# A change to a kernel

A Trainium2 kernel in Tile. Each change is traced through the code before it is run; then its result is given, and at the end why.

## The inputs

From the reference program:

~~~python
kernel_name = 'mk_gps_d4_gnn_r8_0fbc34'
~~~

The reference program's inputs, by name, type and shape:

~~~text
x: float32 [1250, 512]
src: int32 [20000]
dst: int32 [20000]
L0_gnn_W: float32 [512, 512]
L0_gnn_b: float32 [512]
L0_mix_ln1_g: float32 [2, 512]
L0_mix_ln1_b: float32 [2, 512]
L0_mix_ln2_g: float32 [2, 512]
L0_mix_ln2_b: float32 [2, 512]
L0_mix_Wq: float32 [2, 512, 512]
L0_mix_bq: float32 [2, 512]
L0_mix_Wk: float32 [2, 512, 512]
L0_mix_bk: float32 [2, 512]
L0_mix_Wv: float32 [2, 512, 512]
L0_mix_bv: float32 [2, 512]
L0_mix_Wo: float32 [2, 512, 512]
L0_mix_bo: float32 [2, 512]
L0_mix_proj: float32 [2, 256, 64]
L0_mix_W1: float32 [2, 512, 2048]
L0_mix_b1: float32 [2, 2048]
L0_mix_W2: float32 [2, 2048, 512]
L0_mix_b2: float32 [2, 512]
L0_ffn_gate_w: float32 [8, 512]
L0_ffn_w1: float32 [8, 512, 128]
L0_ffn_b1: float32 [8, 128]
L0_ffn_w2: float32 [8, 128, 512]
L0_ffn_b2: float32 [8, 512]
L0_ffn_sw1: float32 [512, 512]
L0_ffn_sb1: float32 [512]
L0_ffn_sw2: float32 [512, 512]
L0_ffn_sb2: float32 [512]
L1_gnn_W_l: float32 [512, 512]
L1_gnn_b_l: float32 [512]
L1_gnn_W_r: float32 [512, 512]
L1_gnn_gamma: float32 [512]
L1_gnn_beta: float32 [512]
L1_mix_norm_w: float32 [1, 1, 512]
L1_mix_w_qkv: float32 [512, 1536]
L1_mix_mem_kv: float32 [2, 8, 64, 8]
L1_mix_w_out: float32 [512, 512]
L1_mix_b_out: float32 [512]
L1_mix_out_norm_w: float32 [1, 1, 512]
L1_ffn_gw1: float32 [512, 256]
L1_ffn_gb1: float32 [256]
L1_ffn_gw2: float32 [256, 8]
L1_ffn_gb2: float32 [8]
L1_ffn_we1: float32 [8, 512, 1024]
L1_ffn_be1: float32 [8, 1024]
L1_ffn_we2: float32 [8, 1024, 512]
L1_ffn_be2: float32 [8, 512]
L2_gnn_W1: float32 [512, 512]
L2_gnn_b1: float32 [512]
L2_gnn_W2: float32 [512, 512]
L2_gnn_b2: float32 [512]
L2_mix_Wqkv: float32 [1536, 512]
L2_mix_Wout: float32 [512, 512]
L2_mix_bout: float32 [512]
L2_ffn_gate_w: float32 [512, 8]
L2_ffn_w1: float32 [8, 512, 256]
L2_ffn_w2: float32 [8, 256, 256]
L2_ffn_w3: float32 [8, 256, 512]
L2_ffn_n1: float32 [8, 256]
L2_ffn_n2: float32 [8, 256]
L3_gnn_W: float32 [512, 512]
L3_gnn_b: float32 [512]
L3_mix_W_v: float32 [512, 512]
L3_mix_W_theta: float32 [512, 512]
L3_ffn_gate_w: float32 [8, 512]
L3_ffn_w1: float32 [8, 512, 256]
L3_ffn_b1: float32 [8, 256]
L3_ffn_w2: float32 [8, 256, 512]
L3_ffn_b2: float32 [8, 512]
~~~

## The kernel

This version passes the check below. Parts that the changes do not touch are left out, as marked.

~~~python
from contextlib import ExitStack
import concourse.bass as bass
import concourse.tile as tile
from concourse import mybir
from concourse._compat import with_exitstack
from concourse.masks import make_identity
F32 = mybir.dt.float32
F16 = mybir.dt.float16
BF16 = mybir.dt.bfloat16
I32 = mybir.dt.int32
AF = mybir.ActivationFunctionType
OP = mybir.AluOpType
AX = mybir.AxisListType
T = 1250
D = 512
P = 128
NT, TP = 10, 125
NC = D // P
CH = [(0, 500), (500, 500), (1000, 250)]
H, C = 8, 64
E = 8
NB = 256
NE = 20000
EC = NE // TP
# ... lines 25 to 44 left out
def gps_d4_kernel(ctx: ExitStack, tc: tile.TileContext, a: dict, out: bass.AP):
# ... lines 46 to 50 left out
    wpool = ctx.enter_context(tc.tile_pool(name="wpool", bufs=3))
    dram = ctx.enter_context(tc.tile_pool(name="dram", bufs=1, space=bass.MemoryType.DRAM))
    psum = ctx.enter_context(tc.tile_pool(name="psum", bufs=8, space=bass.MemoryType.PSUM))
    x = None
    AT = None
# ... lines 56 to 106 left out
    def copy(o, i):
        turn[0] += 1
        if turn[0] % 2:
            nc.vector.tensor_copy(o, i)
        else:
            nc.scalar.copy(o, i)
    def bank():
        return psum.tile([P, 512], F32, tag="ps", name="ps")
    def load_w(src, n=D, engine=None):
        k = src.shape[0] // P
        w = wpool.tile([P, NC, D], F32, tag="w", name="w")
        (engine or nc.sync).dma_start(w[:, :k, :n], src.rearrange("(c p) n -> p c n", p=P))
        return w
    def row_bc(src, n=D):
        r = S.small.tile([P, D], F32, tag="row", name="row")
        nc.sync.dma_start(r[:, :n], bass.AP(tensor=src.tensor, offset=src.offset, ap=[[0, P], [1, n]]))
# ... lines 123 to 127 left out
    def tok(t):
        return slice(t * TP, (t + 1) * TP)
    def fea(c):
        return slice(c * P, (c + 1) * P)
    def mm(o, pairs):
        n = len(pairs)
        for i, (l, r) in enumerate(pairs):
            nc.tensor.matmul(o, l, r, start=(i == 0), stop=(i == n - 1))
    def transposed(src):
        ps = bank()
        for c in range(NC):
            nc.tensor.transpose(ps[:, tok(c)], src[:, fea(c)], ident[:TP, :TP])
        return ps[:, :NC * TP].rearrange("p (c t) -> p c t", t=TP)
    def ln_stats(src):
        st = S.small.tile([TP, NT, 6], F32, tag="st", name="st")
        mv = S.small.tile([TP, NT, 2], F32, tag="mv", name="mv")
        for t in range(NT):
            nc.vector.bn_stats(st[:, t, :], src[:, t, :])
# ... lines 146 to 150 left out
    def ln_tile(o, src, mv, rstd, t):
        nc.vector.tensor_scalar(o, src[:, t, :], mv[:, t, 0:1], rstd[:, t:t + 1],
                                op0=OP.subtract, op1=OP.mult)
    def ln_one(o, src, t, between=lambda: None):
        st = S.small.tile([TP, 6], F32, tag="st1", name="st1", bufs=4)
        nc.vector.bn_stats(st, src[:, t, :])
# ... lines 157 to 161 left out
        nc.vector.tensor_scalar(o, src[:, t, :], mv[:, 0:1], mv[:, 2:3], op0=OP.subtract, op1=OP.mult)
        return mv
    def ln_both(pool):
        xn = nat(pool, "xn")
        xnT = trn(pool, "xnT")
        mv, rstd = ln_stats(x)
        for t in range(NT):
            ln_tile(xn[:, t, :], x, mv, rstd, t)
            copy(xnT[:, :, tok(t)], transposed(xn[:, t, :]))
        return xn, xnT
    def ln_T(pool, src=None, gb=None):
        src = x if src is None else src
        xT = trn(pool, "xnT")
        mv, rstd = ln_stats(src)
        for t in range(NT):
            z = S.small.tile([TP, D], F32, tag="z", name="z")
            ln_tile(z, src, mv, rstd, t)
            ps = transposed(z)
            if gb is None:
                copy(xT[:, :, tok(t)], ps)
# ... lines 182 to 184 left out
    def ln_rows(pool, rows, then):
        xT = trn(pool, "xnT")
        for t in range(NT):
# ... lines 188 to 194 left out
            nc.vector.tensor_scalar(z, x[:, t, :], mv[:, 0:1], mv[:, 2:3], op0=OP.subtract, op1=OP.mult)
            move(nc.sync, rows[tok(t), :], z)
            nc.scalar.copy(xT[:, :, tok(t)], transposed(z))
            then(xT, t)
        return xT
    def add_row(dst, row, engine=None):
        for t in range(NT):
            (engine or nc.gpsimd).tensor_tensor(dst[:, t, :], dst[:, t, :], row[:TP, :], op=OP.add)
    def add_to(dst, ps):
        nc.vector.tensor_tensor(dst, ps, dst, op=OP.add)
# ... lines 205 to 208 left out
    def top2(sc):
        r = []
        for i in range(2):
# ... lines 212 to 216 left out
            first = S.small.tile([TP, NT], F32, tag="first", name="first")
            nc.vector.tensor_reduce(first, eq, AX.X, OP.max)
            oh = S.small.tile([TP, NT, E], F32, tag=f"oh{i}", name=f"oh{i}")
            nc.vector.tensor_tensor(oh, rev, bc(first, E), op=OP.is_equal)
            r += [m, oh]
            if i == 0:
                rest = S.small.tile([TP, NT, E], F32, tag="rest", name="rest")
                nc.vector.scalar_tensor_tensor(rest, oh, -3e38, sc, op0=OP.mult, op1=OP.add)
                sc = rest
        return r
    def softmax8(lg):
# ... lines 228 to 230 left out
        nc.vector.tensor_tensor(s, lg, bc(m, E), op=OP.subtract)
# ... lines 232 to 236 left out
    def choice_weights(m1, m2, soft):
        w1 = S.small.tile([TP, NT], F32, tag="w1", name="w1")
        w2 = S.small.tile([TP, NT], F32, tag="w2", name="w2")
        if soft:
            nc.vector.tensor_tensor(w2, m2, m1, op=OP.subtract)
# ... lines 242 to 253 left out
    def place(tmp, n_, m1, oh1, m2, oh2, soft=True, aside=lambda n: None):
# ... lines 255 to 263 left out
        ps = bank()
# ... lines 265 to 269 left out
        aside(3)
# ... lines 271 to 286 left out
        v.tensor_tensor(q[:, 0, :], end[:, 1, :], n[:, 1, :], op=OP.subtract)
        v.tensor_scalar(q[:, 0, :], q[:, 0, :], 2.0 * SL, None, op0=OP.mult)
        v.tensor_scalar(q[:, 1, :], n[:, 1, :], 2.0 * SL, None, op0=OP.mult)
        v.tensor_tensor(q[:, 2, :], end[:, 0, :], n[:, 0, :], op=OP.subtract)
# ... lines 291 to 297 left out
        slot = sm("r_slot", [TP, NT, E])
        v.tensor_tensor(slot, rank[:, :NT, :], q_(0), op=OP.add)
        v.tensor_tensor(slot, slot, single, op=OP.add)
# ... lines 301 to 320 left out
        ps = bank()
# ... lines 322 to 343 left out
        def weights():
            rest = sm("r_rest", [TP, 2, NT])
            v.tensor_copy(rest[:, 0, :], w1)
            v.tensor_copy(rest[:, 1, :], w2)
            piece = sm("r_piece", [TP, 3, 2, NT], BF16)
            for k in range(3):
                v.tensor_copy(piece[:, k], rest)
                if k < 2:
                    v.tensor_tensor(rest, rest, piece[:, k], op=OP.subtract)
# ... lines 353 to 362 left out
    class Experts:
        def __init__(self, pool, rows, idx, exi, weights, rare, ahead=2, bufs=6):
# ... lines 365 to 385 left out
        def start(self):
            for _ in range(self.ahead):
                self.fetch()
        def each(self, first, last):
            for n in range(first, last):
# ... lines 391 to 400 left out
    def by_feature(pool, xg):
        xgT = pool.tile([P, NC, 2 * SL], F32, tag="xgT", name="xgT", bufs=2)
        for j, g in enumerate(xg):
# ... lines 404 to 408 left out
    def put(pool, ps, i, scale, bias=None):
        y = pool.tile([SL, D], F32, tag="y", name="y", bufs=3)
        if bias is None:
            nc.scalar.mul(y, ps, scale)
        else:
            nc.vector.tensor_tensor(y, ps, bias, op=OP.add)
            nc.scalar.mul(y, y, scale)
        nc.scalar.dma_start(yd[i * SL:(i + 1) * SL, :], y)
    yd = dram.tile([NTI * SL, D], F32, name="yd")
    slots = [const.tile([TP, 2 * NT], I32, name=f"slots{n}") for n in range(4)]
    def arrive(pool, n, t, k):
# ... lines 420 to 422 left out
        tc.keep_in_program_order(nc.vector.tensor_tensor(x[:, t, :], x[:, t, :], y, op=OP.add))
    def arrive_normed(n, place, use):
        with tc.tile_pool(name="came", bufs=1) as pool:
# ... lines 426 to 430 left out
    class Gate:
# ... lines 432 to 434 left out
        def tile(self, xT, t):
            at = t % 4
            if at == 0:
                self.ps = bank()
            mm(self.ps[:E, tok(at)], [(self.gw[:, c, :], xT[:, c, tok(t)]) for c in range(self.kc)])
            if at == 3 or t == NT - 1:
                o = (t - at) * TP
                nc.vector.tensor_copy(self.T[:, o:o + (at + 1) * TP], self.ps[:E, :(at + 1) * TP])
        def logits(self):
            ps = bank()
            for t in range(NT):
                nc.tensor.transpose(ps[:TP, t * E:(t + 1) * E], self.T[:, tok(t)], ident[:E, :E])
# ... lines 447 to 449 left out
    def load_gate(src):
        k = src.shape[0] // P
        g = S.small.tile([P, NC, E], F32, tag="gw", name="gw")
        nc.sync.dma_start(g[:, :k, :], src.rearrange("(c p) e -> p c e", p=P))
        return g
    def expert_row(pool, src, e):
        r = pool.tile([P, D], F32, tag="erow", name="erow", bufs=3)
        nc.sync.dma_start(r, src[bass.ds(e, 1), :].to_broadcast([P, D]))
# ... lines 458 to 477 left out
    EG = 10
    NEG = EC // EG
    adj = dram.tile([T * T + P, 1], F32, name="adj")
    class Graph:
        def __init__(self, pool, first, x):
            self.pool = pool
            self.next = 0
            nc.vector.tensor_scalar(first, x[:, 7:, :].rearrange("p t d -> p (t d)")[:, :T], 3e38, 0.0,
                                    op0=OP.is_gt, op1=OP.is_lt)
            for t in range(NT):
                move(nc.gpsimd, adj[t * TP * T:(t + 1) * TP * T, :].rearrange("(p d) o -> p (d o)", d=T), first)
            nc.gpsimd.dma_start(adj[T * T:T * T + TP, :], first[:, 0:1])
            n = RARE * SL // 8
            for k in range(8):
                r = (NTI - RARE) * SL + k * n
                nc.gpsimd.dma_start(yd[r:r + n, :], first[:n, :D])
            self.count = pool.tile([TP, EC], F32, name="count")
            self.cell = pool.tile([TP, EC], I32, name="cell")
        def start(self, z):
            pool = self.pool
            with tc.tile_pool(name="edges", bufs=1) as ep:
                half = EC // 2
                ei = ep.tile([half, 2, 2, TP], I32, name="ei")
                for k, n in enumerate(("src", "dst")):
# ... lines 502 to 505 left out
                self.keys = dram.tile([EC, TP], F32, name="keys")
                nc.sync.dma_start(self.keys.rearrange("(p c) e -> p (c e)", c=2), kf.rearrange("p c e -> p (c e)"))
# ... lines 508 to 517 left out
            nc.vector.tensor_scalar(self.off, self.key, self.waste, None, op0=OP.subtract)
# ... lines 519 to 524 left out
        def add(self):
# ... lines 526 to 530 left out
            row = pool.tile([TP, EG, TP], F32, tag="keyrow", name="keyrow", bufs=2)
            at = slice(g * EG, (g + 1) * EG)
            k = self.keys[at, :]
            row_in = bass.AP(tensor=k.tensor, offset=k.offset, ap=[[0, TP], [1, EG * TP]])
            move(nc.sync, row.rearrange("p j e -> p (j e)"), row_in)
            n = self.count[:, at]
            for j in range(EG):
                same = pool.tile([TP, TP], F32, tag="same", name="same", bufs=2)
                nc.vector.scalar_tensor_tensor(same, row[:, j, :], self.key[:, g * EG + j:g * EG + j + 1], self.mask,
                                               op0=OP.is_equal, op1=OP.mult, accum_out=n[:, j:j + 1])
            m = pool.tile([TP, EG], F32, tag="first", name="first", bufs=2)
# ... lines 542 to 546 left out
        def fetch(self, pool):
            nonlocal AT, inv_in
            ap = ctx.enter_context(tc.tile_pool(name="adjacency", bufs=1, side="right"))
            AT = ap.tile([TP, NT, T], BF16, name="AT")
            inv_in = ap.tile([P, T], F32, name="inv_in")
            self.into = pool.tile([TP, T], F32, name="into")
            for t in range(NT):
                at = pool.tile([TP, T], F32, tag="at", name="at", bufs=2)
                move(nc.gpsimd, at, adj[t * TP * T:(t + 1) * TP * T, :].rearrange("(p d) o -> p (d o)", d=T))
                nc.vector.tensor_copy(AT[:, t, :], at)
                nc.vector.tensor_reduce(degO[:, t:t + 1], at, AX.X, OP.add)
                if t == 0:
                    nc.gpsimd.tensor_copy(self.into, at)
                else:
                    nc.gpsimd.tensor_tensor(self.into, self.into, at, op=OP.add)
        def degrees(self):
            most = S.small.tile([TP, 1], F32, tag="most", name="most")
            nc.vector.tensor_reduce(most, degO, AX.X, OP.max)
            ps = bank()
            nc.tensor.transpose(ps[:1, :TP], most, ident[:TP, :TP])
            one = S.small.tile([1, 1], F32, tag="one", name="one")
            nc.vector.tensor_reduce(one, ps[:1, :TP], AX.X, OP.max)
            nc.vector.tensor_scalar(heavy, one, 256.0, None, op0=OP.is_gt)
            ps = bank()
            for d in range(NT):
                mm(ps[:TP, d:d + 1], [(self.into[:, tok(d)], ones[:TP, 0:1])])
            nc.vector.tensor_copy(degI, ps[:TP, :NT])
            for c0, cn in CH:
                ps = bank()
                mm(ps[:, :cn], [(ones[:TP, :], self.into[:, c0:c0 + cn])])
                nc.vector.tensor_scalar(inv_in[:, c0:c0 + cn], ps[:, :cn], 1.0, None, op0=OP.max)
            nc.vector.reciprocal(inv_in, inv_in)
    def inv_sqrt_deg(deg):
        r = S.small.tile([TP, NT], F32, tag="dis", name="dis")
# ... lines 581 to 592 stand in the diff
        return ps[:TP, :]
    def gather_T(f, c0, cn, rows):
        ps = bank()
        mm(ps[:, :cn], [(rows[:, s, k, fea(f)], AT[:, s, c0:c0 + cn]) for s in range(NT) for k in range(3)])
        return ps[:, :cn]
    def over(rows, by_node, use):
# ... lines 599 to 607 stand in the diff
                                          .rearrange("(p d) o -> p (d o)", d=T)[:, c0:c0 + cn])
                        lo = pool.tile([TP, 500], BF16, tag="lo", name="lo", bufs=2)
                        nc.vector.tensor_tensor(lo[:, :cn], at[:, :cn], AT[:, s, c0:c0 + cn], op=OP.subtract)
                        for k in range(3):
                            flags = dict(start=(s == 0 and k == 0), stop=(s == NT - 1 and k == 2))
                            if by_node:
                                for (_, o), b in zip(ds, ps):
                                    nc.tensor.matmul(b[:TP, :], lo[:, o:o + TP], rows[:, s, k, :], **flags)
                            else:
                                for f, b in enumerate(ps):
                                    nc.tensor.matmul(b[:, :cn], rows[:, s, k, fea(f)], lo[:, :cn], **flags)
                    if by_node:
                        for (d, _), b in zip(ds, ps):
                            use(d, b[:TP, :])
                    else:
                        for f, b in enumerate(ps):
                            use(f, c0, cn, b[:, :cn])
    soon = {}
    def gained(xT, t, ps, gb):
        g, b, k = gb
        for c in range(NC):
            if c % 2:
                nc.scalar.activation(xT[:, c, tok(t)], ps[:, c, :], AF.Identity, bias=col(b, k + c), scale=col(g, k + c))
            else:
                nc.vector.tensor_scalar(xT[:, c, tok(t)], ps[:, c, :], col(g, k + c), col(b, k + c),
                                        op0=OP.mult, op1=OP.add)
    def l0_front(pool, x0, xn, hs):
        w = load_w(a["L0_gnn_W"])
        b = row_bc(a["L0_gnn_b"])
        bo = row_bc(a["L0_mix_bo"][0])
        yT = trn(pool, "xnT")
        before = None
        for t in range(NT + 1):
            if t < NT:
                mv = ln_one(xn[:, t, :], x0, t)
                r = S.small.tile([TP, 2], F32, tag="r2", name="r2", bufs=4)
                nc.vector.tensor_tensor(r[:, 0:1], mv[:, 2:3], mv[:, 2:3], op=OP.mult)
                nc.scalar.activation(r[:, 1:2], mv[:, 1:2], AF.Sqrt, bias=eps5[:TP], scale=r[:, 0:1])
                nc.vector.reciprocal(r[:, 1:2], r[:, 1:2])
                z = S.small.tile([TP, D], F32, tag="z", name="z")
                nc.vector.tensor_scalar(z, xn[:, t, :], r[:, 1:2], None, op0=OP.mult)
                xnT = S.small.tile([P, NC, TP], F32, tag="xnTt", name="xnTt")
                nc.scalar.copy(xnT, transposed(xn[:, t, :]))
                gained(yT, t, transposed(z), ("L0_mix_ln1_g", "L0_mix_ln1_b", 0))
                nc.gpsimd.tensor_tensor(xn[:, t, :], xn[:, t, :], bo[:TP, :], op=OP.add)
            if before is not None:
                u, m = before
                ps = bank()
                mm(ps[:TP, :], [(m[:, c, :], w[:, c, :]) for c in range(NC)])
                nc.vector.tensor_tensor(hs[:, u, :], ps[:TP, :], b[:TP, :], op=OP.add)
            before = t, xnT
        return yT, z
# ... lines 660 to 671 stand in the diff
            nc.vector.tensor_tensor(x[:, t, :], x[:, t, :], u, op=OP.add)
            nc.gpsimd.tensor_tensor(x[:, t, :], x[:, t, :], xn[:, t, :], op=OP.add)
    NORM = 64.0 ** -0.25
    RATIO = 256.0 ** -0.5
    def l0_attention(pool, i, xm, yT=None, aside=lambda: None):
        if yT is None:
            yT = ln_T(pool, xm, ("L0_mix_ln1_g", "L0_mix_ln1_b", 4 * i))
            add_row(xm, row_bc(a["L0_mix_bo"][i]), nc.vector)
        pj = S.small.tile([P, NB], F32, tag="pj", name="pj", bufs=1)
        nc.sync.dma_start(pj[0:C, :], a["L0_mix_proj"][i])
        nc.sync.dma_start(pj[C:P, :], a["L0_mix_proj"][i])
        cx = pool.tile([P, H, 2, C + 1], F32, tag="cx", name="cx")
        def proj_T(w, c, c0, cn, o, b):
            ps = bank()
            mm(ps[:, :cn], [(w[:, k, fea(c)], yT[:, k, c0:c0 + cn]) for k in range(NC)])
            nc.vector.tensor_scalar(o, ps[:, :cn], col(b, 4 * i + c), NORM, op0=OP.add, op1=OP.mult)
        with tc.tile_pool(name=f"kv{i}", bufs=1) as kp:
            v = kp.tile([TP, NT, H, C + 1], F32, tag="v", name="v")
            nc.vector.memset(v[:, :, :, C:C + 1], 1.0)
            wv = load_w(a["L0_mix_Wv"][i])
            bv = row_bc(a["L0_mix_bv"][i])
            wk = load_w(a["L0_mix_Wk"][i])
            tiny = S.small.tile([P, P], F32, tag="tiny", name="tiny", bufs=1)
            nc.vector.memset(tiny, 1e-4 * RATIO)
            floor = kp.tile([P, H, C + 1], F32, tag="floor", name="floor")
            def values():
                for t in range(NT):
                    ps = bank()
                    mm(ps[:TP, :], [(yT[:, c, tok(t)], wv[:, c, :]) for c in range(NC)])
                    nc.vector.tensor_tensor(v[:, t, :, 0:C], ps[:TP, :].rearrange("p (h c) -> p h c", c=C),
                                            bv[:TP, :].rearrange("p (h c) -> p h c", c=C), op=OP.add)
                ps = bank()
# ... lines 704 to 706 left out
            def keys(c):
                kT = kp.tile([P, T], F32, tag="kT", name="kT", bufs=2)
                for c0, cn in CH:
                    proj_T(wk, c, c0, cn, kT[:, c0:c0 + cn], "L0_mix_bk")
                half = S.small.tile([TP, NT, 2], F32, tag="half", name="half")
                ps = bank()
                for c0, cn in CH:
                    sq = kp.tile([P, 500], F32, tag="sq", name="sq", bufs=2)
                    nc.scalar.activation(sq[:, :cn], kT[:, c0:c0 + cn], AF.Square)
                    for t, o in tiles_of(c0, cn):
                        mm(ps[:TP, 2 * t:2 * t + 2], [(sq[:, o:o + TP], halves)])
                nc.vector.tensor_copy(half, ps[:TP, :2 * NT].rearrange("p (t h) -> p t h", h=2))
                return kT, half
            def dashes(kT, low, t0):
                ex = kp.tile([TP, 2, 2, NB], F32, tag="ex", name="ex", bufs=7)
                ps = [bank() for _ in range(2)]
                for u in range(2):
                    for j in range(2):
                        hp = slice(j * C, (j + 1) * C)
                        mm(ps[j][:TP, u * NB:(u + 1) * NB], [(kT[hp, tok(t0 + u)], pj[hp, :])])
# ... lines 727 to 733 left out
            def weighted(c, low, half):
# ... lines 735 to 748 left out
                for j in range(2):
                    nc.scalar.activation(f[:, j, :], f[:, j, :], AF.Exp, bias=ng[:, j:j + 1], scale=-1.0)
                    w = kp.tile([TP, NT, C + 1], F32, tag=f"vw{j}", name=f"vw{j}", bufs=2)
# ... lines 752 to 754 left out
            class Context:
                def __init__(self, c, vw, ex):
                    self.c, self.vw, self.ex = c, vw, ex
                    self.ps = [bank() for _ in range(2)]
# ... lines 759 to 764 left out
                def end(self):
                    for j in range(2):
                        ct = kp.tile([C + 1, NB], F32, tag="ct", name="ct", bufs=2)
                        nc.scalar.copy(ct, self.ps[j][:C + 1, :NB])
# ... lines 769 to 777 left out
            aside()
            kT, half = keys(0)
            for c in range(NC):
# ... lines 781 to 788 left out
                aside()
# ... lines 790 to 792 left out
                if c + 1 < NC:
                    kT, half = keys(c + 1)
# ... lines 795 to 798 left out
        with tc.tile_pool(name=f"q{i}", bufs=1) as qp:
            wq = load_w(a["L0_mix_Wq"][i])
            wo = load_w(a["L0_mix_Wo"][i])
# ... lines 802 to 823 left out
            def mixed(t, qf):
                qfT = qp.tile([P, H, 2, TP], F32, tag="qfT", name="qfT", bufs=2)
                for h in range(0, H, 2):
                    ps = bank()
                    for k in range(4):
                        nc.tensor.transpose(ps[:, tok(k)], qf[:, h + k // 2, (k % 2) * P:(k % 2 + 1) * P],
# ... lines 830 to 845 left out
                copy(oT, transposed(ov.rearrange("p h c -> p (h c)")))
                ps = bank()
                mm(ps[:TP, :], [(oT[:, c, :], wo[:, c, :]) for c in range(NC)])
                add_to(xm[:, t, :], ps[:TP, :])
            before = None
            for c0, cn in CH:
# ... lines 852 to 856 left out
                for t, o in tiles_of(c0, cn):
# ... lines 858 to 860 left out
                    aside()
                    before = t, qf
            mixed(*before)
    def l0_mlp(pool, i, xm):
        yT = ln_T(pool, xm, ("L0_mix_ln2_g", "L0_mix_ln2_b", 4 * i))
        add_row(xm, row_bc(a["L0_mix_b2"][i]), nc.vector)
        with tc.tile_pool(name=f"mlp{i}", bufs=1) as mp:
# ... lines 868 to 872 left out
    def layer0_mixers():
# ... lines 874 to 876 left out
        with tc.tile_pool(name="l0a", bufs=1) as pool:
            xn = nat(pool, "xn")
            hs = nat(pool, "hs")
            with tc.tile_pool(name="l0n", bufs=1) as lp:
# ... lines 881 to 884 left out
                yT, z = l0_front(pool, x0, xn, hs)
                graph.start(z)
            for i in range(2):
                if i == 0:
                    l0_attention(pool, i, xn, yT, graph.add)
                else:
                    l0_attention(pool, i, xn)
                if i == 0:
                    while graph.next < NEG:
                        graph.add()
                    l0_mlp(pool, i, xn)
                else:
                    gscope.close()
                    x = ctx.enter_context(tc.tile_pool(name="rows", bufs=1, side="right")).tile([TP, NT, D], F32, name="x")
                    with tc.tile_pool(name="fetch", bufs=1) as fp:
                        graph.fetch(fp)
                        load_x(nc.gpsimd, x)
                        l0_mlp(pool, i, xn)
                        graph.degrees()
            with tc.tile_pool(name="gnn", bufs=1) as gp:
                l0_gnn(gp, hs, xn)
# ... lines 906 to 915 left out
    def layer0_ffn():
        DF = 128
        rows = dram.tile([T, D], F32, name="rows0")
        with tc.tile_pool(name="l0o", bufs=1) as op:
            def weights(e, n):
                w1 = op.tile([P, NC, DF], F32, tag="w1", name="w1", bufs=4)
                nc.sync.dma_start(w1, a["L0_ffn_w1"][bass.ds(e, 1), :, :].rearrange("o (c p) f -> p (o c) f", p=P))
                b1 = op.tile([P, 1], F32, tag="b1", name="b1", bufs=4)
                nc.sync.dma_start(b1, a["cols"][:, bass.ds(e + COL["L0_ffn_b1"], 1)])
                w2 = op.tile([P, D], F32, tag="w2", name="w2", bufs=4)
                nc.sync.dma_start(w2, a["L0_ffn_w2"][bass.ds(e, 1), :, :].rearrange("o f h -> f (o h)"))
# ... lines 927 to 930 left out
            def shared():
                hs = {}
                def hidden(c0, cn):
                    hs[c0] = op.tile([P, NC, 500], F32, tag="shT", name="shT", bufs=2)
                    for f in range(NC):
                        ps = bank()
                        mm(ps[:, :cn], [(sw1[:, c, fea(f)], xT[:, c, c0:c0 + cn]) for c in range(NC)])
                        nc.scalar.activation(hs[c0][:, f, :cn], ps[:, :cn], AF.Relu, bias=col("L0_ffn_sb1", f))
                        yield
                def output(c0, cn):
                    for t, o in tiles_of(c0, cn):
                        ps = bank()
                        mm(ps[:TP, :], [(hs[c0][:, k, o:o + TP], sw2[:, k, :]) for k in range(NC)])
# ... lines 944 to 948 left out
            def pieces(n):
                for _ in range(n):
                    next(shared, None)
            shared = shared()
            with tc.tile_pool(name="l0b", bufs=1) as pool:
                gate = Gate(pool, load_gate(a["L0_ffn_gate_w"]))
                for t in range(NT + 1):
                    if t < NT:
                        z = pool.tile([TP, D], F32, tag="z", name="z", bufs=5)
                        ln_one(z, x, t)
                        move(nc.sync, rows[tok(t), :], z)
                        nc.scalar.copy(xT[:, :, tok(t)], transposed(z))
# ... lines 961 to 964 left out
                idx, exi, slot_weights = place(pool, 3, m1, oh1, m2, oh2, soft=False, aside=pieces)
# ... lines 966 to 970 left out
            with tc.tile_pool(name="l0e", bufs=1) as pool:
                def use(_, loads):
                    for tiles, (w1, b1, w2, b2), xg in loads:
# ... lines 974 to 980 left out
                        for j, t in enumerate(tiles):
# ... lines 982 to 989 left out
    class LinearAttention:
# ... lines 991 to 993 left out
        def q_start(self, pool, t, wq):
            ps = bank()
            mm(ps[:TP, :], [(self.xT[:, c, tok(t)], wq[:, c, :]) for c in range(NC)])
# ... lines 997 to 1000 left out
            nc.vector.tensor_tensor(q, pv, bc(m, C), op=OP.subtract)
# ... lines 1002 to 1009 left out
        def q_end(self, pool, q):
            qT = pool.tile([P, NC, TP], F32, tag="qT", name="qT", bufs=3)
            nc.scalar.copy(qT, transposed(q.rearrange("p h c -> p (h c)")))
# ... lines 1013 to 1022 left out
        def v_tile(self, v, t, wv):
            ps = bank()
            mm(ps[:TP, :], [(self.xT[:, c, tok(t)], wv[:, c, :]) for c in range(NC)])
            if self.rs is None:
                nc.scalar.copy(v[:, t, :], ps[:TP, :])
            else:
                nc.scalar.mul(v[:, t, :], ps[:TP, :], self.rs[:, t:t + 1])
        def v_mem(self):
# ... lines 1031 to 1036 left out
            nc.scalar.copy(self.mv, ps[:NMEM, :])
        def k_start(self, kp, c, wk, row):
            nk = T if self.mem is None else T + NMEM
            kT = kp.tile([P, T + NMEM], F32, tag="kT", name="kT", bufs=2)
            for c0, cn in CH:
                ps = bank()
                mm(ps[:, :cn], [(wk[:, k, fea(c)], self.xT[:, k, c0:c0 + cn]) for k in range(NC)])
                if row is None:
                    nc.scalar.copy(kT[:, c0:c0 + cn], ps[:, :cn])
                else:
                    nc.vector.tensor_tensor(kT[:, c0:c0 + cn], ps[:, :cn], row[:, c0:c0 + cn], op=OP.mult)
            if self.mem is not None:
                nc.sync.dma_start(kT[:, T:nk], self.mem[0][2 * c:2 * c + 2].rearrange("h c n -> (h c) n"))
            m = S.small.tile([P, 2], F32, tag="km", name="km")
            nc.vector.tensor_reduce(m[:, 0:1], kT[:, :nk], AX.X, OP.max, negate=True)
            nc.scalar.activation(kT[:, :nk], kT[:, :nk], AF.Exp, bias=m[:, 0:1], accum_out=m[:, 1:2])
            nc.vector.reciprocal(m[:, 1:2], m[:, 1:2])
            if self.scale != 1.0:
                nc.vector.tensor_scalar(m[:, 1:2], m[:, 1:2], self.scale, None, op0=OP.mult)
            return kT, m
        def k_end(self, kp, c, kT, m, v, wo):
            kn = kp.tile([TP, NT, P], F32, tag="kn", name="kn", bufs=1)
            for t0 in range(0, NT, 4):
                k = min(4, NT - t0)
                ps = bank()
                for j in range(k):
                    nc.tensor.transpose(ps[:TP, fea(j)], kT[:, tok(t0 + j)], ident)
                copy(kn[:, t0:t0 + k, :], ps[:TP, :k * P].rearrange("p (t d) -> p t d", d=P))
            pairs = [(v[:, t, fea(c)], kn[:, t, :]) for t in range(NT)]
            if self.mem is not None:
                ps = bank()
                nc.tensor.transpose(ps[:NMEM, :P], kT[:, T:T + NMEM], ident)
                km = S.small.tile([NMEM, P], F32, tag="kmn", name="kmn")
                copy(km, ps[:NMEM, :P])
                pairs.append((self.mv[:, fea(c)], km))
            ps = bank()
            mm(ps[:, :P], pairs)
            cb = S.small.tile([P, P], F32, tag="cb", name="cb")
            nc.vector.memset(cb, 0.0)
            for j in range(2):
                b = slice(j * C, (j + 1) * C)
                nc.vector.tensor_copy(cb[b, b], ps[b, b])
# ... lines 1079 to 1092 stand in the diff
            xn = nat(pool, "n1")
            xnT = trn(pool, "xnT")
            wv, wk, wo = soon["L1"]
            rs = S.small.tile([TP, NT], F32, tag="rs", name="rs", bufs=1)
            att = LinearAttention(pool, xnT, 64.0 ** -0.5, rs, a["L1_mix_mem_kv"])
            v = nat(pool, "n2")
            def turn(t, _, mv):
                n = S.small.tile([TP, 1], F32, tag="norm", name="norm", bufs=3)
                nc.scalar.activation(n, mv[:, 1:2], AF.Sqrt, scale=float(D))
                nc.vector.tensor_scalar(n, n, mv[:, 2:3], 1e-12, op0=OP.mult, op1=OP.max)
                nc.vector.reciprocal(rs[:, t:t + 1], n)
                nc.scalar.copy(xnT[:, :, tok(t)], transposed(xn[:, t, :]))
                if t:
                    att.v_tile(v, t - 1, wv)
            arrive_normed(3, lambda _, t: xn[:, t, :], turn)
            att.v_tile(v, NT - 1, wv)
            for t in range(NT):
                tc.keep_in_program_order(nc.gpsimd.tensor_tensor(x[:, t, :], x[:, t, :], xn[:, t, :], op=OP.add))
            nc.sync.dma_start(scales.rearrange("(t p) o -> p (t o)", p=TP), rs)
# ... lines 1112 to 1123 stand in the diff
            for f in range(NC):
                for c0, cn in CH:
                    nc.vector.tensor_tensor(mT[:, f, c0:c0 + cn], gather_T(f, c0, cn, rows), inv_in[:, c0:c0 + cn], op=OP.mult)
            def more(f, c0, cn, ps):
                nc.vector.tensor_tensor(ps, ps, inv_in[:, c0:c0 + cn], op=OP.mult)
                add_to(mT[:, f, c0:c0 + cn], ps)
            over(rows, False, more)
            hT = pool.tile([P, NC, T], F32, tag="n1", name="hT")
            for f in range(NC):
                st = S.small.tile([P, 5, 6], F32, tag="bst", name="bst")
                for c0, cn in CH:
                    ps = bank()
                    mm(ps[:, :cn], [(wr[:, c, fea(f)], xnT[:, c, c0:c0 + cn]) for c in range(NC)]
                       + [(wl[:, c, fea(f)], mT[:, c, c0:c0 + cn]) for c in range(NC)])
                    nc.scalar.activation(hT[:, f, c0:c0 + cn], ps[:, :cn], AF.Identity, bias=col("L1_gnn_b_l", f))
                    for k in range(c0 // 250, (c0 + cn) // 250):
                        nc.vector.bn_stats(st[:, k, :], hT[:, f, k * 250:(k + 1) * 250])
                mv = S.small.tile([P, 2], F32, tag="bmv", name="bmv")
                nc.vector.bn_aggr(mv, st.rearrange("p k s -> p (k s)"))
                g = S.small.tile([P, 2], F32, tag="bg", name="bg")
                nc.scalar.activation(g[:, 0:1], mv[:, 1:2], AF.Sqrt, bias=eps5)
                nc.vector.reciprocal(g[:, 0:1], g[:, 0:1])
                nc.vector.tensor_tensor(g[:, 0:1], g[:, 0:1], col("L1_gnn_gamma", f), op=OP.mult)
                nc.vector.tensor_tensor(g[:, 1:2], mv[:, 0:1], g[:, 0:1], op=OP.mult)
                nc.vector.tensor_tensor(g[:, 1:2], col("L1_gnn_beta", f), g[:, 1:2], op=OP.subtract)
                nc.scalar.activation(hT[:, f, :], hT[:, f, :], AF.Relu, bias=g[:, 1:2], scale=g[:, 0:1])
            b = row_bc(a["L1_mix_b_out"])
            ow = row_bc(a["L1_mix_out_norm_w"])
            nc.gpsimd.tensor_scalar(ow, ow, SQD, None, op0=OP.mult)
            def turned_back(t):
                ps = bank()
                for c in range(NC):
                    nc.tensor.transpose(ps[:TP, fea(c)], hT[:, c, tok(t)], ident)
# ... lines 1157 to 1169 left out
            with tc.tile_pool(name="l1o", bufs=1) as op:
                att.out(op, wq, use)
    def layer1_ffn():
        KH = 8
        rows = dram.tile([T, D], F32, name="rows1")
        with tc.tile_pool(name="l1o", bufs=1) as op:
            c0 = COL["L1_ffn_be1"]
            late = []
            def weights(e, n):
                pools = [wpool] * 3 + [op] if n % 2 == 0 and n < experts.often else [late[0]] * 4
                w = [p.tile([P, NC, D], F32, tag="w", name="w", bufs={wpool: 3, op: 1}.get(p, 4)) for p in pools]
                for u in range(2):
                    nc.sync.dma_start(w[u], a["L1_ffn_we1"][bass.ds(e, 1), :, u * D:(u + 1) * D]
                                      .rearrange("o (c p) h -> p (o c) h", p=P))
                b1 = op.tile([P, KH], F32, tag="b1", name="b1", bufs=3)
                nc.sync.dma_start(b1, a["cols"][:, bass.ds(e * KH + c0, KH)])
                for u in range(2):
                    nc.sync.dma_start(w[2 + u], a["L1_ffn_we2"][bass.ds(e, 1), u * D:(u + 1) * D, :]
                                      .rearrange("o (k p) d -> p (o k) d", p=P))
                return w[0:2], b1, w[2:4], expert_row(op, a["L1_ffn_be2"], e)
            with tc.tile_pool(name="l1b", bufs=1) as pool:
# ... lines 1191 to 1194 left out
                def then(xT, t):
                    for q0, cn in CH:
# ... lines 1197 to 1202 left out
                        for t, _ in tiles_of(q0, cn):
# ... lines 1204 to 1212 left out
            with tc.tile_pool(name="l1e", bufs=1) as pool:
                late.append(pool)
                def use(_, loads):
                    for tiles, (w1, b1, w2, b2), xg in loads:
                        xgT = by_feature(pool, xg)
                        ns = len(tiles) * SL
                        hT = [pool.tile([P, NC, 2 * SL], F32, tag=f"hT{u}", name=f"hT{u}", bufs=2) for u in range(2)]
                        for f in range(KH):
                            ps = bank()
                            mm(ps[:, :ns], [(w1[f // NC][:, c, fea(f % NC)], xgT[:, c, :ns]) for c in range(NC)])
                            nc.scalar.activation(hT[f // NC][:, f % NC, :ns], ps[:, :ns], AF.Gelu, bias=b1[:, f:f + 1])
                        for j, t in enumerate(tiles):
                            ps = bank()
                            mm(ps, [(hT[k // NC][:, k % NC, j * SL:(j + 1) * SL], w2[k // NC][:, k % NC, :]) for k in range(KH)])
                            put(pool, ps, t, wsl[:, t:t + 1], b2)
                def last():
                    soon["L2"] = [load_w(a["L2_mix_Wqkv"][:, k * D:(k + 1) * D]) for k in (2, 1)] + [load_w(a["L2_mix_Wout"])]
                experts.run(use, last)
    def layer2_mixers():
        with tc.tile_pool(name="l2x", bufs=1) as pool:
            xn = nat(pool, "n1")
            xnT = trn(pool, "xnT")
            wv, wk, wo = soon["L2"]
            att = LinearAttention(pool, xnT, 1.0)
            v = nat(pool, "n2")
            def turn(t, *_):
                nc.scalar.copy(xnT[:, :, tok(t)], transposed(xn[:, t, :]))
                if t:
                    att.v_tile(v, t - 1, wv)
            arrive_normed(0, lambda _, t: xn[:, t, :], turn)
            att.v_tile(v, NT - 1, wv)
            row = S.small.tile([P, D], F32, tag="bias", name="bias", bufs=1)
# ... lines 1245 to 1256 stand in the diff
                    nc.gpsimd.tensor_tensor(x[:, t, :], x[:, t, :], row[:TP, :], op=OP.add)
                att.out(op, wq, use)
            sT = pool.tile([P, NC, T], F32, tag="n2", name="sT")
            for f in range(NC):
                for c0, cn in CH:
                    nc.vector.tensor_tensor(sT[:, f, c0:c0 + cn], gather_T(f, c0, cn, rows), xnT[:, f, c0:c0 + cn], op=OP.add)
            over(rows, False, lambda f, c0, cn, ps: add_to(sT[:, f, c0:c0 + cn], ps))
            with tc.tile_pool(name="l2g", bufs=1) as gp:
                ffn_unit(gp, sT, w1, w2, AF.Relu, lambda f: col("L2_gnn_b1", f), plain_finish(x))
    def rsqrt(pool, v, tag):
        n = v.shape[-1]
        r = pool.tile([SL, n], F32, tag=tag, name=tag)
        h = pool.tile([SL, n], F32, tag=tag + "h", name=tag + "h")
        nc.vector.tensor_scalar(h.bitcast(I32), v.bitcast(I32), 1, None, op0=OP.logical_shift_right)
        nc.vector.tensor_scalar(r.bitcast(I32), h.bitcast(I32), -1.0, float(0x5f3759df), op0=OP.mult, op1=OP.add)
        for _ in range(3):
            nc.vector.tensor_tensor(h, r, r, op=OP.mult)
            nc.vector.tensor_tensor(h, h, v, op=OP.mult)
            nc.vector.tensor_scalar(h, h, -0.5, 1.5, op0=OP.mult, op1=OP.add)
            nc.vector.tensor_tensor(r, r, h, op=OP.mult)
        return r
    def layer2_ffn():
        DH = 256
        GT = 9
        rows = dram.tile([T, D], F32, name="rows2")
        with tc.tile_pool(name="l2o", bufs=1) as op:
            def cols_of(e, name, tag):
                n = op.tile([P, 2], F32, tag=tag, name=tag, bufs=4)
                nc.sync.dma_start(n, a["cols"][:, bass.ds(e * 2 + COL[name], 2)])
                return n
            class Half:
                def __init__(self):
# ... lines 1289 to 1295 left out
            def weights1(e, n):
                w1 = half1().rearrange("p (c n) -> p c n", c=NC)
                nc.sync.dma_start(w1, a["L2_ffn_w1"][bass.ds(e, 1), :, :].rearrange("o (c p) h -> p (o c) h", p=P))
                return w1
            with tc.tile_pool(name="l2b", bufs=1) as pool:
# ... lines 1301 to 1307 left out
            with tc.tile_pool(name="l2e", bufs=1) as pool:
# ... lines 1309 to 1320 left out
                class Group:
# ... lines 1322 to 1327 left out
                    def first(self, source):
# ... lines 1329 to 1331 left out
                        for _ in self.loads:
# ... lines 1333 to 1345 left out
                    def second(self):
# ... lines 1347 to 1349 left out
                        for i, (o, tiles) in zip(self.loads, self.at):
# ... lines 1351 to 1353 left out
                            nc.sync.dma_start(w2, a["L2_ffn_w2"][bass.ds(e, 1), :, :].rearrange("o (c p) h -> p (o c) h", p=P))
# ... lines 1355 to 1368 left out
                    def third(self):
                        for i, (o, tiles) in zip(self.loads, self.at):
# ... lines 1371 to 1373 left out
                            nc.sync.dma_start(w3, a["L2_ffn_w3"][bass.ds(e, 1), :, :].rearrange("o (c p) h -> p (o c) h", p=P))
# ... lines 1375 to 1380 left out
                            for j, t in enumerate(tiles):
# ... lines 1382 to 1384 left out
                def use(loads, source):
                    n = -(-len(loads) // 3)
                    g = [Group([experts.loads[k][0] for k in loads[i * n:(i + 1) * n]]) for i in range(3)]
                    g[0].first(source)
                    g[1].first(source)
                    g[0].second()
                    g[2].first(source)
# ... lines 1392 to 1397 left out
    def layer3_mixers():
        with tc.tile_pool(name="l3a", bufs=1) as pool:
            xnT, hs = trn(pool, "xnT"), nat(pool, "hs")
            dis = inv_sqrt_deg(degI)
            rows = pool.tile([TP, NT, 3, D], BF16, name="hs3")
            sums = [bank() for _ in range(NC)]
            w = []
            def product(t):
                ps = bank()
                mm(ps[:TP, :], [(xnT[:, c, tok(t)], w[0][:, c, :]) for c in range(NC)])
                nc.scalar.mul(hs[:, t, :], ps[:TP, :], dis[:, t:t + 1])
                thirds(pool, hs[:, t, :], rows[:, t])
            def turn(t, xn, _):
                if t == 0:
                    w.append(load_w(a["L3_gnn_W"], engine=nc.gpsimd))
                nc.scalar.copy(xnT[:, :, tok(t)], transposed(xn))
                for c in range(NC):
                    nc.tensor.matmul(sums[c][:, c * P:], xn[:, fea(c)], xn[:, c * P:],
# ... lines 1416 to 1418 left out
            arrive_normed(1, lambda pool, _: pool.tile([TP, D], F32, tag="xn", name="xn", bufs=3), turn)
# ... lines 1420 to 1424 left out
            for c in range(NC):
                copy(gram[:, c, c * P:], sums[c][:, c * P:])
            for c in range(1, NC):
# ... lines 1428 to 1430 left out
                copy(gram[:, c, :c * P], ps[:, :c * P])
            over(rows, True, lambda d, ps: add_to(hs[:, d, :], ps))
            def graph(t):
                ps = gather(t, rows)
                u = S.small.tile([TP, D], F32, tag="u", name="u")
                nc.vector.tensor_tensor(u, ps, hs[:, t, :], op=OP.add)
                nc.vector.scalar_tensor_tensor(u, u, dis[:, t:t + 1], b[:TP, :], op0=OP.mult, op1=OP.add)
# ... lines 1438 to 1442 left out
            for c in range(NC):
                ps = bank()
                mm(ps, [(gram[:, k, fea(c)], wv[:, k, :]) for k in range(NC)])
                copy(half[:, c, :], ps)
# ... lines 1447 to 1452 left out
            mean = S.small.tile([P, D], F32, tag="row", name="row")
            nc.scalar.copy(mean[:TP, :], ps[:TP, :])
            add_row(x, mean)
            graph(1)
            for c in range(NC):
                ps = bank()
                mm(ps, [(wt[:, k, fea(c)], half[:, k, :]) for k in range(NC)])
                nc.scalar.mul(kv[:, c, :], ps, 1.0 / (T * D ** 0.5))
            for t in range(NT):
# ... lines 1462 to 1464 left out
                mm(ps[:TP, :], [(xnT[:, c, tok(t)], kv[:, c, :]) for c in range(NC)])
                add_to(x[:, t, :], ps[:TP, :])
    def layer3_ffn():
        DF = 256
        rows = dram.tile([T, D], F32, name="rows3")
        with tc.tile_pool(name="l3o", bufs=1) as op:
            def weights(e, n):
# ... lines 1472 to 1475 left out
                nc.sync.dma_start(w1, a["L3_ffn_w1"][bass.ds(e, 1), :, :].rearrange("o (c p) f -> p (o c) f", p=P))
                nc.sync.dma_start(b1, a["cols"][:, bass.ds(e * 2 + COL["L3_ffn_b1"], 2)])
                nc.sync.dma_start(w2, a["L3_ffn_w2"][bass.ds(e, 1), :, :].rearrange("o (k p) d -> p (o k) d", p=P))
                return w1, b1, w2, expert_row(op, a["L3_ffn_b2"], e)
            with tc.tile_pool(name="l3b", bufs=1) as pool:
# ... lines 1481 to 1487 left out
            with tc.tile_pool(name="l3e", bufs=1) as pool:
                def use(_, loads):
                    for tiles, (w1, b1, w2, b2), xg in loads:
# ... lines 1491 to 1497 left out
                        for j, t in enumerate(tiles):
# ... lines 1499 to 1502 left out
            with tc.tile_pool(name="take", bufs=1) as pool:
                for t in range(NT):
                    for k in range(2):
                        arrive(pool, 2, t, k)
                    move(nc.sync, out[tok(t), :], x[:, t, :])
    for stage in (layer0_mixers, layer0_ffn, layer1_mixers, layer1_ffn,
                  layer2_mixers, layer2_ffn, layer3_mixers, layer3_ffn):
        with tc.tile_pool(name="small", bufs=2) as S.small:
# ... lines 1511 to 1513 left out
def _layout(inputs):
    import numpy as np
    given = {k: np.asarray(v) for k, v in inputs.items()}
    packed = {n for n, _ in COLS}
    arrays = {k: np.ascontiguousarray(v.T if k in _TURNED else v) for k, v in given.items() if k not in packed}
    arrays["L0_mix_proj"] = np.ascontiguousarray(given["L0_mix_proj"].transpose(0, 2, 1))
    arrays["cols"] = np.ascontiguousarray(
        np.concatenate([given[n].reshape(-1, P) for n, _ in COLS], axis=0).T)
# ... lines 1522 to 1538 left out
~~~

## The check

Each version is built for the chip and then run in the instruction-level simulator with its race detector on. The run must end, and the outputs must be finite and agree with the reference within bounds. A version can fail by a data race, a semaphore race, a deadlock, NaN or inf, wrong values, a read of memory that it has not written, or a refusal by the build. The simulator fills memory that was never written with NaN and refuses most reads of bytes that still belong to an earlier tile. Tile gives a tile its slot at its first write; tiles of one tag take their slots in the order in which the code first writes them, while other ready work may be reordered; a deadlock over slots is found when the kernel is built.

## Change 1, to the kernel above

~~~diff
--- before.py
+++ after.py
@@ -581,12 +581,13 @@
         nc.scalar.activation(r, deg, AF.Sqrt, bias=ones[:TP, 0:1])
         nc.vector.reciprocal(r, r)
         return r
-    def thirds(pool, src, o):
-        nc.scalar.copy(o[:, 0, :], src)
-        rest = pool.tile([TP, D], F32, tag="rest3", name="rest3")
-        nc.vector.tensor_tensor(rest, src, o[:, 0, :], op=OP.subtract)
-        nc.scalar.copy(o[:, 1, :], rest)
-        nc.vector.tensor_tensor(o[:, 2, :], rest, o[:, 1, :], op=OP.subtract)
+    def thirds(pool, src, o, bufs=1):
+        order = tc.keep_in_program_order
+        order(nc.scalar.copy(o[:, 0, :], src))
+        rest = pool.tile([TP, D], F32, tag="rest3", name="rest3", bufs=bufs)
+        order(nc.vector.tensor_tensor(rest, src, o[:, 0, :], op=OP.subtract))
+        order(nc.scalar.copy(o[:, 1, :], rest))
+        order(nc.vector.tensor_tensor(o[:, 2, :], rest, o[:, 1, :], op=OP.subtract))
     def gather(d, rows):
         ps = bank()
         mm(ps[:TP, :], [(AT[:, s, tok(d)], rows[:, s, k, :]) for s in range(NT) for k in range(3)])
@@ -599,9 +600,9 @@
         some = nc.values_load(heavy[0:1, 0:1], min_val=0, max_val=1)
         with tc.If(some > 0):
             with tc.tile_pool(name="over", bufs=1) as pool:
+                ps = [bank() for _ in range(4)]
                 for c0, cn in CH:
                     ds = tiles_of(c0, cn)
-                    ps = [bank() for _ in range(len(ds) if by_node else NC)]
                     for s in range(NT):
                         at = pool.tile([TP, 500], F32, tag="at", name="at", bufs=2)
                         nc.sync.dma_start(at[:, :cn], adj[s * TP * T:(s + 1) * TP * T, :]
@@ -660,12 +661,17 @@
     def l0_gnn(pool, hs, xn):
         dis = inv_sqrt_deg(degO)
         rows = pool.tile([TP, NT, 3, D], BF16, name="hs3")
-        for t in range(NT):
-            nc.scalar.mul(hs[:, t, :], hs[:, t, :], dis[:, t:t + 1])
-            thirds(pool, hs[:, t, :], rows[:, t])
+        first = [bank() for _ in range(4)]
+        for s in range(NT):
+            nc.scalar.mul(hs[:, s, :], hs[:, s, :], dis[:, s:s + 1])
+            thirds(pool, hs[:, s, :], rows[:, s], 3)
+            for d, ps in enumerate(first):
+                for k in range(3):
+                    nc.tensor.matmul(ps[:TP, :], AT[:, s, tok(d)], rows[:, s, k, :],
+                                     start=(s == 0 and k == 0), stop=(s == NT - 1 and k == 2))
         over(rows, True, lambda d, ps: add_to(hs[:, d, :], ps))
         for t in range(NT):
-            ps = gather(t, rows)
+            ps = first[t][:TP, :] if t < 4 else gather(t, rows)
             u = S.small.tile([TP, D], F32, tag="u", name="u")
             nc.vector.tensor_tensor(u, ps, hs[:, t, :], op=OP.add)
             nc.scalar.activation(u, u, AF.Relu, scale=dis[:, t:t + 1])
@@ -1079,14 +1085,17 @@
             ps = bank()
             mm(ps, [(cb, wo[:, c, :])])
             nc.scalar.mul(self.mix[:, c, :], ps, m[:, 1:2])
-        def keys(self, kp, wk, row, v, wo):
+        def keys(self, kp, wk, row, v, wo, aside):
             last = None
             for c in range(NC):
                 k = self.k_start(kp, c, wk, row)
+                aside()
                 if c:
                     self.k_end(kp, c - 1, *last, v, wo)
+                    aside()
                 last = k
             self.k_end(kp, NC - 1, *last, v, wo)
+            aside()
     def layer1_mixers():
         scales = dram.tile([T, 1], F32, name="scales")
         with tc.tile_pool(name="l1x", bufs=1) as pool:
@@ -1112,12 +1121,14 @@
             wr = load_w(a["L1_gnn_W_r"])
             att.v_mem()
             rows = pool.tile([TP, NT, 3, D], BF16, name="n3")
-            for t in range(NT):
-                thirds(pool, xn[:, t, :], rows[:, t])
+            left = iter(range(NT))
+            def aside():
+                for _, t in zip(range(2), left):
+                    thirds(pool, xn[:, t, :], rows[:, t])
             with tc.tile_pool(name="l1k", bufs=1) as kp:
                 row = kp.tile([P, T], F32, name="row")
                 nc.sync.dma_start(row, bass.AP(tensor=scales.tensor, offset=scales.offset, ap=[[0, P], [1, T]]))
-                att.keys(kp, wk, row, v, wo)
+                att.keys(kp, wk, row, v, wo, aside)
             wl = load_w(a["L1_gnn_W_l"])
             wq = normed_w(0, norm_gain())
             mT = pool.tile([P, NC, T], F32, tag="n2", name="mT")
@@ -1245,12 +1256,14 @@
             r1, r2 = row_bc(a["L2_mix_bout"]), row_bc(a["L2_gnn_b2"])
             nc.gpsimd.tensor_tensor(row, r1, r2, op=OP.add)
             rows = pool.tile([TP, NT, 3, D], BF16, name="n3")
-            for t in range(NT):
-                thirds(pool, xn[:, t, :], rows[:, t])
+            left = iter(range(NT))
+            def aside():
+                for _, t in zip(range(2), left):
+                    thirds(pool, xn[:, t, :], rows[:, t])
             wq = load_w(a["L2_mix_Wqkv"][:, :D])
             w1, w2 = load_w(a["L2_gnn_W1"]), load_w(a["L2_gnn_W2"])
             with tc.tile_pool(name="l2k", bufs=1) as kp:
-                att.keys(kp, wk, None, v, wo)
+                att.keys(kp, wk, None, v, wo, aside)
             with tc.tile_pool(name="l2o", bufs=1) as op:
                 def use(t, rows):
                     add_to(x[:, t, :], rows)
~~~

### Trace

1. Hunks in order.
- `thirds`: gains `bufs=1`, passed to tag "rest3"; its four instructions are wrapped in `tc.keep_in_program_order`.
- `over`: four "ps" banks are taken once before the `CH` loop, not once per chunk.
- `l0_gnn`: four new "ps" banks `first`; 120 matmuls into them inside the scale loop; `thirds(..., 3)`; tiles 0 to 3 read `first[t]` instead of `gather`.
- `keys`: new argument `aside`, called after each `k_start` and `k_end`.
- `layer1_mixers`, `layer2_mixers`: the `thirds` loop becomes `aside`, two tiles per call, writing `rows` ("n3") and "rest3" in the outer pool.

2. Does `aside` cover all ten tiles? In `keys`: c=0 gives one call, c=1,2,3 give two each, and the final `k_end` gives one: 8 calls. `zip(range(2), left)` draws from `range(2)` first, so on the third draw it stops without consuming an item of `left`. Call 1 takes t=0,1, call 3 takes t=4,5, call 5 takes t=8,9, and calls 6 to 8 find `left` empty. All of `rows[:, 0..9]` is written inside `keys`. The first reader, `gather_T(f, c0, cn, rows)`, follows `att.keys` in both layers.

3. Is `xn` intact when the delayed `thirds` reads it? In layer 1 `xn` has tag "n1", and the next tile of that tag is `hT`, first written after `over`. In layer 2 no other "n1" tile is printed. `k_start` and `k_end` write `kT`, `kn`, `m`, `km`, `cb` and `self.mix`, never `xn`. The values split are the same as before.

4. "rest3" buffers. Layers 1, 2 and 3 call `thirds` with `bufs=1`, matching those pools' own `bufs=1`. Each `rest` is last read by `o[:, 2, :] = rest - o[:, 1, :]` in the same call, so the next call's slot waits only on earlier instructions. In "gnn" the tag grows from 1 to 3 slots of 512 × 4 = 2048 bytes, 4 KiB more per partition. Pool sizes are partly left out, so the total cannot be formed.

5. Can the forced order form a cycle? The ordered instructions are scalar copy, vector subtract, scalar copy, vector subtract, each depending on the one before it in trace order. The other ordered instructions are the vector add in `arrive` and the gpsimd add in layer 1. Every added edge points from earlier to later traced code, so the edges alone make no cycle. The definition of `keep_in_program_order` is not printed.

6. The new matmuls. Output `ps[:TP, :]` is 125 × 512 fp32, one bank. Stationary `AT[:, s, tok(d)]` is bf16 [125, 125], moving `rows[:, s, k, :]` is bf16 [125, 512], so both contract over 125 partitions. Trip s=0: d=0, k=0 starts bank 0, k=1,2 add; d=1, k=0 starts bank 1. The Trainium skill, "PSUM — Partial Sum Buffer", states that a start clears the written-bits only of the bank holding the output, so the four open groups do not disturb each other. Trip s=5 adds only. Trip s=9, k=2 stops each group after 30 terms, the same set `gather(d, rows)` sums. `rows[:, s]` is written by `thirds` just above, and `AT` by `graph.fetch` earlier.

7. Does `over` alter what `first` summed? Its `use` writes `hs[:, d, :]` only; `rows` and `AT` are read. The loop afterwards adds `first[t][:TP, :]` to the updated `hs[:, t, :]`, as before.

8. Bank count in `l0_gnn`. The pool is `bufs=8`, one tag. `first` holds 4 slots from s=0 until the reads after the `If`. `over` now asks for exactly 4: 4 + 4 = 8. Does anything else hold a slot? The last banks of `graph.degrees` are read by `tensor_scalar(inv_in...)` with no dependence on the `If`, so they release. Lines 580 to 583 show `inv_sqrt_deg` using `activation` and `reciprocal` with no bank. Inside the `If` body no other `bank()` is called. Tag order is `first`, then the `over` banks, then `gather(4..9)`; the gather banks are first written after the `over` banks in code order and reuse slots freed by the end of the block or by `first[0..3]` being read. With the old per-chunk allocation the body would have asked for 4 + 4 + 2 tiles against 4 free slots; the hoist removes that demand. The count fits with no margin.

9. Bank count in the other calls. Layer 1 and 2: every `gather_T` bank is read at once by the `tensor_tensor` that calls it, so 8 slots are free or freeing. Layer 3: `sums` holds 4 banks, read by `copy(gram[:, c, c * P:], sums[c][:, c * P:])` before `over` in the code; even held, 4 + 4 = 8. Lines 1428 to 1430 are left out.

10. Reuse of the hoisted banks across chunks. By node: chunk (0,500) has 4 tiles, (500,500) has 4, (1000,250) has 2. `zip(ds, ps)` stops at 2 in the last chunk, so banks 2 and 3 are neither written nor read there. By feature, `enumerate(ps)` gives 4 = `NC`. Each chunk opens with `start=(s == 0 and k == 0)` on each bank it uses, which overwrites the earlier sum. The reads `b[:TP, :]` and `b[:, :cn]` cover exactly the written range, 250 columns in the last chunk. The next chunk's start matmul writes a tile that `use` read, and in `more` also wrote in place on the vector engine; these are accesses to one tile, for which Tile records the write-after-read and write-after-write edges. The same skill page says vector writes leave the bits alone, and the start flag makes their state irrelevant.

11. Neighbours on the engines. In `keys`, the scalar copies of `thirds` sit among `Exp` activations. The Trainium skill, "ScalarE: Activation LUTs", states copy is in every table set, so no function is missing. The vector subtracts take two SBUF inputs that both start at partition 0. `k_start` uses `accum_out` within one instruction, and its result `m[:, 1:2]` is a tracked tile. The removed loops carried no explicit waits.

12. Weighing. No step reached a fault. Coverage of `rows` is complete, accumulation flags are per bank, and reads match writes. The riskiest new access is `first` held across `tc.If` while the block needs four more banks; `ps = [bank() for _ in range(4)]` placed before the chunk loop closes it at exactly 8 of 8. A slot deadlock at build is the possible failure ranked first, then lack of space from the 4 KiB in "gnn"; neither follows from the printed lines. The forecast is a pass.

Verdict before the run: it passes the check (chance of passing: 73 in 100).

### Result

The version passed the check.

## Why change 1 passed

A near version deadlocked:

~~~text
DeadlockException: Deadlock detected!
Tile w_8934 (needed by I-8935, InstDMACopy from kernel.py::118) is waiting for a slot of tag 'w' (without tag= or offset=, a tile's tag is its name) of pool 'wpool' (bufs=3); all of that tag's slots are held by w_7598, w_7600, w_8928.
Tile ps_6908 (needed by I-6904, BassTileConditionalBlock from kernel.py::600) is waiting for a slot of tag 'ps' (without tag= or offset=, a tile's tag is its name) of pool 'psum' (bufs=8); only 4 of that tag's slots are held (by ps_6706, ps_6707, ps_6708, ps_6709), but this control-flow block can't start until as many are free as its body uses.
[cut]
~~~

From that version to this one (the hunks that bear on the fault; 4 others are left out):

~~~diff
--- before.py
+++ after.py
@@ -600,7 +601,7 @@
         with tc.If(some > 0):
             with tc.tile_pool(name="over", bufs=1) as pool:
+                ps = [bank() for _ in range(4)]
                 for c0, cn in CH:
                     ds = tiles_of(c0, cn)
-                    ps = [bank() for _ in range(len(ds) if by_node else NC)]
                     for s in range(NT):
                         at = pool.tile([TP, 500], F32, tag="at", name="at", bufs=2)
~~~

The tight place is the `psum` pool, `bufs=8`, one tag "ps". In `l0_gnn`, `first = [bank() for _ in range(4)]` keeps 4 slots until `first[t][:TP, :]` is read after `over`, so 4 are left for the `tc.If` block.

The deciding rule comes from the message: a control-flow block "can't start until as many are free as its body uses". In the near version the body called `bank()` inside `for c0, cn in CH`, 4 + 4 + 2 = 10 tiles by node, more than 4 slots could meet. ps_6908, needed by block I-6904, waited while ps_6706 to ps_6709, likely `first`, held their slots, and their readers come after the block. The wait of w_8934 on tag 'w' is likely a consequence of that stall.

With `ps = [bank() for _ in range(4)]` above the chunk loop, the body uses 4, and 4 + 4 = 8. Reuse is sound by the code, since each chunk opens with `start=(s == 0 and k == 0)`.

The per-chunk line also stands in the original kernel, which passes with `bufs=8`, so the block cannot be waiting for 10 free slots; how the build counts a tag that the body reuses is not shown. There `gather` ran only after `over`, and `sums` is read before it, so no printed bank was held across the block. Hoisting alone: not run.

On a chip. No chip run of this version is shown, and a pass in the simulator leaves that open.

The trace in hindsight. Step 8 decided it, counting 4 + 4 = 8 and naming the 4 + 4 + 2 demand of per-chunk allocation, which the near version's message bears out.

Steps 8 and 10 took the chunk counts 4, 4, 2 from `CH` and `TP`, with `tiles_of` unprinted. Step 5 assumed the meaning of `keep_in_program_order` and listed only its printed uses. Steps 4 and 9 rested on left-out lines.

The pass settles both doubts of step 12 at build: no slot deadlock, and the 4 KiB in "gnn" fits. It does not show whether `some > 0` held, so the bank reuse of step 10 rests on the code.

To carry over. When a change holds PSUM tiles from before a `tc.If` block until after it, add the held slots to the tiles of that tag that the body allocates, counting every trip of an unrolled Python loop, and compare the sum with that tag's `bufs`. A larger sum need not be a danger when no slots are held across the block: the original body's 10 tiles by node passed with none held. Tiles taken once above the body's loop count once, and here each reuse opens with its own `start`.
